# A change to a kernel

A Trainium2 kernel in Tile for eight cores. Each change is traced through the code before it is run; then its result is given, and at the end why.

## The inputs

From the reference program:

~~~python
kernel_name = 'mk_sandwich_d1_jaxref_r4_e3824c'
~~~

The reference program's inputs, by name, type and shape, before any split over the cores:

~~~text
L0_attn_x: bfloat16 [8, 1024, 512]
L0_attn_w_project: bfloat16 [1536, 512]
L0_attn_w_out: bfloat16 [512, 512]
L0_ffn_gate_w: bfloat16 [512, 64]
L0_ffn_bias: bfloat16 [64]
L0_ffn_w_gate: bfloat16 [64, 512, 192]
L0_ffn_w_up: bfloat16 [64, 512, 192]
L0_ffn_w_down: bfloat16 [64, 192, 512]
L0_ffn_ws_gate: bfloat16 [512, 192]
L0_ffn_ws_up: bfloat16 [512, 192]
L0_ffn_ws_down: bfloat16 [192, 512]
~~~

## The kernel

This version passes the check below. Parts that the changes do not touch are left out, as marked.

~~~python
import itertools
import ml_dtypes
import numpy as np
import concourse.bass as bass
from concourse import mybir
from concourse.kernels.custom_comms.mesh import (
    tile_mesh_allgather_device,
    tile_mesh_alltoall_device,
)
F32 = mybir.dt.float32
F16 = mybir.dt.float16
BF = mybir.dt.bfloat16
I32 = mybir.dt.int32
ALU = mybir.AluOpType
AF = mybir.ActivationFunctionType
AX = mybir.AxisListType
GROUPS = [list(range(8))]
CAP = 96
TAKE = (6, 6, 6, 4, 3, 2)
EPS = 1e-5
def input_shard_spec():
    cores = ("core_a", "core_b", "hbm")
    return {
        "L0_attn_x": (None, cores, None),
        "L0_ffn_w_gate": (cores, None, None),
        "L0_ffn_w_up": (cores, None, None),
        "L0_ffn_w_down": (cores, None, None),
    }
def _tables():
    i = np.arange(128)
    big = np.zeros((128, 4, 128), np.float32)
    big[:, 0] = np.eye(128)
    big[:, 1] = (i[:, None] <= i[None, :]).astype(np.float32)
    big[:, 2] = (i[:, None] < i[None, :]).astype(np.float32)
    big[:, 3, 0] = i
    big[:, 3, 64:128] = np.arange(64)[None, :] * CAP + 1
    pid = np.zeros((8, 16), np.float32)
    pid[:, 0:8] = np.eye(8)
    pid[:, 8:16] = (np.arange(8)[:, None] * 8 + np.arange(8)[None, :]) * 64
    iot = np.zeros((128, 144), np.float32)
    iot[:, 0:CAP] = np.arange(CAP)[None, :]
    iot[:, 96] = i * 128.0
    return big.reshape(128, 512), pid, np.eye(64, dtype=np.float16), iot.astype(np.float16)
def kernel(tc, ins, outs):
# ... lines 45 to 56 left out
    X2 = nc.dram_tensor("x2_rows", [8, 8, 128, 512], F16)
    CUM = nc.dram_tensor("cum_rows", [64, 64, 128], F16)
    YE = nc.dram_tensor("ye_rows", [8, 8, CAP, 512], BF)
    pid = nc.sync.partition_id()
    from contextlib import ExitStack
    with ExitStack() as es:
        pool = lambda **kw: es.enter_context(tc.tile_pool(**kw))
        cst = pool(name="cst", bufs=1)
        big = pool(name="big", bufs=3)
        ew = pool(name="ew", bufs=1)
        wk = pool(name="wk", bufs=2)
        sm = pool(name="sm", bufs=2)
        ptp = pool(name="ptp", bufs=3)
        gp = pool(name="gp", bufs=4)
        ps_s = pool(name="ps_s", bufs=2, space=bass.MemoryType.PSUM)
        ps_a = pool(name="ps_a", bufs=1, space=bass.MemoryType.PSUM)
        ps_m = pool(name="ps_m", bufs=2, space=bass.MemoryType.PSUM)
        def misc(shape, dt, name):
            return ps_m.tile(shape, dt, name=name, tag="misc")
        x_sb = cst.tile([128, 8, 512], BF, name="x_sb")
# ... lines 77 to 79 left out
                in_=x_in[2 * p : 2 * p + 2].rearrange("b t h -> t b h"),
            )
        t16 = cst.tile([128, 3, 128], F16, name="t16")
        nc.scalar.dma_start(out=t16[:], in_=d_b16[:, :].rearrange("p (a b) -> p a b", a=3))
        tbf = cst.tile([128, 128], BF, name="tbf")
        nc.scalar.dma_start(out=tbf[:], in_=d_bbf[:, :])
        wq_nat = cst.tile([64, 3, 512], BF, name="wq_nat")
        nc.scalar.dma_start(
            out=wq_nat[:],
            in_=w_project[:, :].rearrange("(t r) h -> r t h", t=3)[bass.ds(nc.scalar.partition_id() * 64, 64)],
        )
        wo_nat = cst.tile([128, 4, 512], BF, name="wo_nat", tag="wohsh")
        nc.scalar.dma_start(out=wo_nat[:], in_=w_out[:, :].rearrange("(a p) d -> p a d", p=128))
        t32 = cst.tile([128, 128], F32, name="t32")
        iot = cst.tile([128, 144], F16, name="iot")
        id16, tri_inc, tri_str = t16[:, 0, :], t16[:, 1, :], t16[:, 2, :]
        tri_lt = tri_str
        idbf = tbf[:, :]
        iota_p, e96 = t32[:, 0:1], t32[:, 64:128]
        pidt = cst.tile([128, 16], F32, name="pidt")
        esel = cst.tile([64, 8], F16, name="esel")
        bias_t = cst.tile([128, 64], BF, name="bias_t")
        gw = cst.tile([128, 4, 64], BF, name="gw")
        wsg = cst.tile([128, 4, 2, 192], BF, name="wsg")
        wsd = cst.tile([96, 2, 512], BF, name="wsd")
        def late_loads():
            nc.sync.dma_start(out=gw[:], in_=ins["L0_ffn_gate_w"][:, :].rearrange("(c p) e -> p c e", p=128))
            nc.sync.dma_start(out=bias_t[:], in_=ins["L0_ffn_bias"][:].partition_broadcast(128))
            nc.sync.dma_start(out=wsg[:, :, 0, :], in_=ins["L0_ffn_ws_gate"][:, :].rearrange("(c p) f -> p c f", p=128))
            nc.sync.dma_start(out=wsg[:, :, 1, :], in_=ins["L0_ffn_ws_up"][:, :].rearrange("(c p) f -> p c f", p=128))
            nc.sync.dma_start(out=t32[:], in_=d_big[:, 384:512])
            nc.sync.dma_start(out=iot[:], in_=d_iot[:, :])
            nc.sync.dma_start(out=pidt[:], in_=d_pid[bass.ds(pid, 1), :].partition_broadcast(128).rearrange("p a b -> p (a b)"))
            nc.sync.dma_start(out=esel[:], in_=d_eye[:, bass.ds(pid * 8, 8)])
            nc.sync.dma_start(out=wsd[:], in_=ins["L0_ffn_ws_down"][:, :].rearrange("(a p) d -> p a d", p=96))
        ones16 = cst.tile([128, 32], F16, name="ones16")
        nc.vector.memset(ones16[:], 1.0)
        zeros64 = cst.tile([64, 16], F32, name="zeros64")
        nc.vector.memset(zeros64[:], 0.0)
        mhalf = cst.tile([128, 2], F32, name="mhalf")
        nc.gpsimd.memset(mhalf[:], -0.5)
        rcs = cst.tile([128, 8, 16], F32, name="rcs")
        XT = [big.tile([128, 8, 1024], F16, name=f"xt{p}", tag="big") for p in range(4)]
        def rstd_of(mv, n, name, pool_pow=False):
            r = sm.tile([128, n, 1], F32, name=name)
# ... lines 125 to 128 left out
            v = sm.tile([128, n, 1], F32, name=name + "_v")
            t = sm.tile([128, n, 1], F32, name=name + "_t")
            nc.vector.tensor_scalar_add(out=v[:], in0=mv[:, :, 1:2], scalar1=EPS)
            ri = r[:].bitcast(I32)
            nc.vector.tensor_scalar(out=ri, in0=v[:].bitcast(I32), scalar1=1, scalar2=None, op0=ALU.logical_shift_right)
            nc.vector.tensor_scalar(out=ri, in0=ri, scalar1=-1.0, scalar2=float(0x5F1FFFF9), op0=ALU.mult, op1=ALU.add)
            for c2, c1_ in ((0.703952253, 0.703952253 * 2.38924456), (0.5, 1.5)):
# ... lines 136 to 139 left out
        def stats(srcs, name, pool_pow=False):
            n = len(srcs)
            st = sm.tile([128, n, 6], F32, name=name + "_st")
            mv = sm.tile([128, n, 2], F32, name=name + "_mv")
            for b in range(n):
                nc.vector.bn_stats(out=st[:, b, :], in_=srcs[b])
                nc.vector.bn_aggr(out=mv[:, b, :], in_=st[:, b, :])
            return mv, rstd_of(mv, n, name + "_rs", pool_pow)
        def ln1_stats(lo, hi):
            st = sm.tile([128, hi - lo, 6], F32, name=f"l1s{lo}", bufs=1)
            mv = sm.tile([128, hi - lo, 2], F32, name=f"l1m{lo}", bufs=1)
            for b in range(lo, hi):
                nc.vector.bn_stats(out=st[:, b - lo, :], in_=x_sb[:, b, :])
                nc.vector.bn_aggr(out=mv[:, b - lo, :], in_=st[:, b - lo, :])
            return mv, rstd_of(mv, hi - lo, f"l1r{lo}")
        def ln1(p, mv, rs, o):
            xn = wk.tile([128, 2, 512], F16, name="xn", tag="h16", bufs=2)
            tp = misc([128, 2, 4, 128], F16, "xtp")
            mine = wk.tile([128, 2, 512], F16, name="mine", bufs=2)
            for b in range(2):
                nc.vector.tensor_scalar(
                    out=xn[:, b, :], in0=x_sb[:, 2 * p + b, :], scalar1=mv[:, o + b, 0:1], scalar2=rs[:, o + b, :],
                    op0=ALU.subtract, op1=ALU.mult,
                )
                for c in range(4):
                    nc.tensor.transpose(tp[:, b, c, :], xn[:, b, c * 128 : (c + 1) * 128], id16)
            nc.scalar.copy(mine[:, 0], tp[:, 0].rearrange("p c t -> p (c t)"))
            nc.vector.tensor_copy(mine[:, 1], tp[:, 1].rearrange("p c t -> p (c t)"))
            tile_mesh_allgather_device(
                tc, XT[p][:], mine[:].rearrange("p b f -> p (b f)"), "R p f -> S p R f", replica_groups=GROUPS, stream="x"
            )
        wT = cst.tile([128, 4, 3, 64], BF, name="wT")
        woT = cst.tile([128, 8, 512], BF, name="woT")
        def prep_weights():
            tp = misc([128, 4, 3, 64], BF, "wtp")
            for c in range(4):
                for t in range(3):
                    nc.tensor.transpose(tp[:, c, t, :], wq_nat[:, t, c * 128 : (c + 1) * 128], idbf[0:64, 0:64])
            nc.scalar.copy(wT[:], tp[:])
        def prep_wout():
            for r2 in range(4):
                tp = misc([128, 2, 4, 128], BF, "wotp")
                for i in range(2):
                    r = 2 * r2 + i
                    for o in range(4):
                        for half in range(2):
                            nc.tensor.transpose(
                                tp[64 * half : 64 * half + 64, i, o, :],
                                wo_nat[:, o, r * 64 : (r + 1) * 64], idbf,
                            )
                nc.vector.tensor_copy(
                    woT[:, 2 * r2 : 2 * r2 + 2, :], tp[:].rearrange("p i o t -> p i (o t)")
                )
        def qkv(p, res):
            xv = XT[p][:].rearrange("p r (b c t) -> p r b c t", b=2, c=4)
            qk = [wk.tile([128, 1024], F16, name=f"qk{t}") for t in range(2)]
            v = wk.tile([128, 2, 8, 64], F16, name="v")
            res.extend(qk + [v])
            def proj(t, half):
                ps = misc([128, 512], F32, "qkps")
                for c in range(4):
                    for b in range(2):
                        nc.tensor.matmul(
                            ps[64 * b : 64 * b + 64, :], lhsT=wT[:, c, t, :],
                            rhs=xv[:, 4 * half : 4 * half + 4, b, c, :],
                            start=(c == 0), stop=(c == 3),
                        )
                nc.scalar.copy(qk[t][:, half * 512 : (half + 1) * 512], ps[:])
            proj(0, 0)
            yield
            proj(1, 0)
            yield
            for half in range(2):
                ps = misc([128, 2, 4, 64], F32, "vps")
                for b in range(2):
                    for r in range(4):
                        for c in range(4):
                            nc.tensor.matmul(
                                ps[:, b, r, :], lhsT=xv[:, 4 * half + r, b, c, :], rhs=wT[:, c, 2, :],
                                start=(c == 0), stop=(c == 3),
                            )
                nc.vector.tensor_copy(v[:, :, 4 * half : 4 * half + 4], ps[:])
                yield
            proj(0, 1)
            yield
            proj(1, 1)
            yield
        def attention(p, res, oXs):
            qT, kT, v = res
            oT = wk.tile([128, 1024], F16, name="oT", bufs=1)
            steps = [(qc, j) for qc in range(2) for j in range(4 * qc + 4)]
            acc = {}
            def scores(qc, j):
                q0 = max(128 * j, 512 * qc)
                w = 512 * (qc + 1) - q0
                pt = ptp.tile([128, 4, 512], F16, name="pt")
                for pr in range(2):
                    s_ps = ps_s.tile([128, 2, 512], F32, name="s_ps")
# ... lines 238 to 253 left out
            def values(qc, j, pt, c0, w):
                last = 4 * qc + 3
                if j == 0:
                    acc["o"] = ps_a.tile([128, 512], F32, name="o_ps")
                    acc["l"] = ps_a.tile([128, 512], F32, name="l_ps")
# ... lines 259 to 272 left out
                if j == last:
                    lt = wk.tile([128, 16, 32], F32, name="lt", tag="f32")
# ... lines 275 to 277 left out
                    rb = wk.tile([128, 16, 32], F32, name="rb", tag="f32")
                    nc.vector.tensor_copy(rb[:], rc.to_broadcast([128, 16, 32]))
                    rl = wk.tile([128, 512], F32, name="rl", tag="f32")
# ... lines 281 to 292 left out
            oX = wk.tile([128, 8, 128], F16, name="oX", bufs=1)
# ... lines 294 to 297 left out
        def attention_safe(p, res, oXs):
            qT, kT, v = res
            oT = wk.tile([128, 1024], F16, name="oT", bufs=1)
            scale = float(1.0 / np.sqrt(32.0))
            for qc in range(2):
                o_ps = ps_a.tile([128, 512], F32, name="o_ps")
                l_ps = ps_a.tile([128, 512], F32, name="l_ps")
                for bh in range(4):
                    hs = slice(32 * bh, 32 * bh + 32)
                    for qt in range(4):
                        q0 = 512 * qc + 128 * qt
                        n = q0 // 128 + 1
                        s_ps = ps_s.tile([128, 2, 512], F32, name="s_ps")
# ... lines 311 to 321 left out
                        nm = sm.tile([128, 1], F32, name="nm")
                        nc.vector.tensor_reduce(out=nm[:], in_=sv[:, 0 : 128 * n], axis=AX.X, op=ALU.max)
                        nc.vector.tensor_scalar(out=nm[:], in0=nm[:], scalar1=-scale, scalar2=None, op0=ALU.mult)
                        pn = ptp.tile([128, 4, 512], F16, name="pn", tag="pt")
# ... lines 326 to 346 left out
                rl = wk.tile([128, 512], F32, name="rl", tag="f32")
# ... lines 348 to 350 left out
            oX = wk.tile([128, 8, 128], F16, name="oX", bufs=1)
            tile_mesh_alltoall_device(
                tc, oX[:], oT[:].rearrange("p (s t) -> p s t", s=8), replica_groups=GROUPS, stream="o"
            )
            oXs.append(oX)
        t_sb = cst.tile([128, 8, 512], F32, name="t_sb")
        c1 = cst.tile([128, 8], F32, name="c1")
        inc = cst.tile([64, 64], F32, name="inc")
        exc = cst.tile([64, 64], F32, name="exc")
        slot_i = cst.tile([128, 8, 6], I32, name="slot_i")
        w_k = cst.tile([128, 8, 6], F32, name="w_k")
        kf = cst.tile([128, 8, 8], F32, name="kf")
        def post(p, oXs, xo, routed):
            oX = oXs[0]
            aps = [misc([128, 512], F32, "a_ps") for _ in range(2)]
            for r in range(8):
                for b in range(2):
                    nc.tensor.matmul(
                        aps[b][:], lhsT=oX[64 * b : 64 * b + 64, r, :], rhs=woT[64 * b : 64 * b + 64, r, :],
                        start=(r == 0), stop=(r == 7),
                    )
            mv, rs = stats([a[:] for a in aps], "l2", p < 2)
            nc.vector.tensor_tensor(
                out=c1[:, 2 * p : 2 * p + 2].unsqueeze(2), in0=mv[:, :, 0:1], in1=rs[:], op=ALU.mult
            )
            for b in range(2):
                nc.vector.scalar_tensor_tensor(
                    out=t_sb[:, 2 * p + b, :], in0=aps[b][:], scalar=rs[:, b, :], in1=x_sb[:, 2 * p + b, :],
                    op0=ALU.mult, op1=ALU.add,
                )
            yield from norm2(p, xo, routed)
        def norm2(p, xo, routed):
            mv2, rs2 = stats([t_sb[:, 2 * p + b, :] for b in range(2)], "l3", p < 2)
            xn2 = wk.tile([128, 2, 512], F16, name="xn2", tag="h16", bufs=2)
# ... lines 385 to 393 left out
            yield -4
            tp = misc([128, 4, 2, 128], F16, "x2tp")
            for b in range(2):
                for c in range(4):
                    nc.tensor.transpose(tp[:, c, b, :], xn2[:, b, c * 128 : (c + 1) * 128], id16)
            xn2T = wk.tile([128, 4, 2, 128], F16, name="xn2T", bufs=1)
            nc.vector.tensor_copy(xn2T[:], tp[:])
            xo.append(xn2T)
            yield -1
        def router(p, xo, ro):
            xn2T = xo[0]
            lg = misc([128, 2, 64], F32, "lg")
            for b in range(2):
                for c in range(4):
                    nc.tensor.matmul(lg[:, b, :], lhsT=xn2T[:, c, b, :], rhs=gw[:, c, :], start=(c == 0), stop=(c == 3))
            sc = sm.tile([128, 2, 64], F32, name="sc")
            nc.scalar.activation(out=sc[:], in_=lg[:], func=AF.Tanh, scale=0.5)
            nc.vector.tensor_scalar(out=sc[:], in0=sc[:], scalar1=0.5, scalar2=0.5, op0=ALU.mult, op1=ALU.add)
            sb = sm.tile([128, 2, 64], F32, name="sb")
            nc.vector.tensor_tensor(out=sb[:], in0=sc[:], in1=bias_t[:].unsqueeze(1).to_broadcast([128, 2, 64]), op=ALU.add)
            g4 = sb[:].rearrange("p b (g i) -> p (b g) i", i=8)
            hi1 = sm.tile([128, 16, 4], F32, name="hi1")
            lo1 = sm.tile([128, 16, 4], F32, name="lo1")
            V = nc.vector.tensor_tensor
            V(out=hi1[:], in0=g4[:, :, 0:4], in1=g4[:, :, 4:8], op=ALU.max)
            V(out=lo1[:], in0=g4[:, :, 0:4], in1=g4[:, :, 4:8], op=ALU.min)
            n = 4
            hi, lo = hi1, lo1
            while n > 1:
                n //= 2
                h2 = sm.tile([128, 16, n], F32, name=f"hi_{n}")
                l2 = sm.tile([128, 16, n], F32, name=f"lo_{n}")
                m2 = sm.tile([128, 16, n], F32, name=f"mi_{n}")
                V(out=h2[:], in0=hi[:, :, 0:n], in1=hi[:, :, n : 2 * n], op=ALU.max)
                V(out=m2[:], in0=hi[:, :, 0:n], in1=hi[:, :, n : 2 * n], op=ALU.min)
                V(out=l2[:], in0=lo[:, :, 0:n], in1=lo[:, :, n : 2 * n], op=ALU.max)
                V(out=l2[:], in0=l2[:], in1=m2[:], op=ALU.max)
                hi, lo = h2, l2
            gs = sm.tile([128, 2, 8], F32, name="gs")
            V(out=gs[:].rearrange("p b g -> p (b g)").unsqueeze(2), in0=hi[:], in1=lo[:], op=ALU.add)
            cmp = sm.tile([128, 2, 8, 8], F32, name="cmp")
            V(
# ... lines 436 to 438 left out
            pen = sm.tile([128, 2, 8], F32, name="pen")
            nc.vector.tensor_reduce(out=pen[:].unsqueeze(3), in_=cmp[:], axis=AX.X, op=ALU.add)
            nc.vector.tensor_scalar(out=pen[:], in0=pen[:], scalar1=3.5, scalar2=-1e30, op0=ALU.is_gt, op1=ALU.mult)
            tmp = sm.tile([128, 2, 64], F32, name="tmp")
            V(
                out=tmp[:].rearrange("p b (g i) -> p (b g) i", i=8), in0=g4,
                in1=pen[:].rearrange("p b g -> p (b g)").unsqueeze(2).to_broadcast([128, 16, 8]), op=ALU.add,
            )
            top = sm.tile([128, 2, 8], F32, name="top")
            for b in range(2):
                nc.vector.max(out=top[:, b, :], in_=tmp[:, b, :])
            sel = sm.tile([128, 2, 64], F16, name="sel")
            V(out=sel[:], in0=tmp[:], in1=top[:, :, 5:6].to_broadcast([128, 2, 64]), op=ALU.is_ge)
            yield -3
            cps = misc([64, 2, 128], F32, "cps")
            for b in range(2):
                nc.tensor.matmul(cps[:, b, :], lhsT=sel[:, b, :], rhs=tri_inc, start=True, stop=True)
            cum = sm.tile([64, 2, 128], F16, name="cum")
            nc.vector.tensor_copy(cum[:], cps[:])
            cumX = sm.tile([64, 8, 256], F16, name="cumX", bufs=1)
            tile_mesh_allgather_device(
                tc, cumX[:], cum[:].rearrange("p b t -> p (b t)"), "R p f -> S p R f", replica_groups=GROUPS, stream="c"
            )
            ro.append((sc, sel, tmp, top, cumX))
            yield -3
        def totals(p, ro):
            cumX = ro[0][4]
            V = nc.vector.tensor_tensor
            cv = cumX[:].rearrange("p r (b t) -> p b r t", b=2)
            for b in range(2):
                nc.sync.dma_start(out=CUM[:, 16 * p + 8 * b : 16 * p + 8 * b + 8, :], in_=cv[:, b])
            tot = sm.tile([64, 16], F32, name="tot")
            nc.vector.tensor_copy(tot[:].rearrange("p (b r) -> p b r", b=2), cv[:, :, :, 127])
            sl = slice(16 * p, 16 * p + 16)
            nc.vector.tensor_tensor_scan(
                out=inc[:, sl], data0=tot[:], data1=zeros64[:],
                initial=(0.0 if p == 0 else inc[:, 16 * p - 1 : 16 * p]), op0=ALU.add, op1=ALU.add,
            )
            V(out=exc[:, sl], in0=inc[:, sl], in1=tot[:], op=ALU.subtract)
            yield
        def slots(p, ro):
            sc, sel, tmp, top, _ = ro[0]
            V = nc.vector.tensor_tensor
            sl = slice(16 * p, 16 * p + 16)
            wv = sm.tile([128, 2, 64], F32, name="wv")
            V(out=wv[:], in0=sc[:], in1=sel[:], op=ALU.mult)
            ws = sm.tile([128, 2, 1], F32, name="ws")
            nc.vector.tensor_reduce(out=ws[:], in_=wv[:], axis=AX.X, op=ALU.add)
            nc.vector.reciprocal(ws[:], ws[:])
            for b in range(2):
                nc.vector.tensor_scalar(out=wv[:, b], in0=wv[:, b], scalar1=ws[:, b], scalar2=2.5, op0=ALU.mult, op1=ALU.mult)
            yield
            ob = sm.tile([64, 2, 8], F32, name="ob")
            V(
                out=ob[:], in0=exc[:, sl].rearrange("p (b r) -> p b r", b=2),
                in1=pidt[0:64, 0:8].unsqueeze(1).to_broadcast([64, 2, 8]), op=ALU.mult,
            )
            obr = sm.tile([64, 2, 1], F32, name="obr")
            nc.vector.tensor_reduce(out=obr[:], in_=ob[:], axis=AX.X, op=ALU.add)
            ob16 = sm.tile([64, 2], F16, name="ob16")
            nc.vector.tensor_scalar_min(out=ob16[:].unsqueeze(2), in0=obr[:], scalar1=1024.0)
            obb = sm.tile([64, 2, 128], F16, name="obb")
            nc.vector.tensor_copy(obb[:], ob16[:].unsqueeze(2).to_broadcast([64, 2, 128]))
            pps = misc([128, 2, 64], F32, "pps")
            for b in range(2):
                nc.tensor.matmul(pps[:, b, :], lhsT=tri_str, rhs=sel[:, b, :], start=True, stop=False)
                nc.tensor.matmul(pps[:, b, :], lhsT=obb[:, b, :], rhs=id16[0:64, 0:64], start=False, stop=True)
            vld = sm.tile([128, 2, 64], F32, name="vld")
            nc.vector.tensor_scalar(out=vld[:], in0=pps[:], scalar1=float(CAP) - 0.5, scalar2=None, op0=ALU.is_lt)
            V(out=wv[:], in0=wv[:], in1=vld[:], op=ALU.mult)
            key = sm.tile([128, 2, 64], F32, name="key")
            V(out=key[:], in0=pps[:], in1=e96.unsqueeze(1).to_broadcast([128, 2, 64]), op=ALU.add)
            V(out=vld[:], in0=vld[:], in1=sel[:], op=ALU.mult)
            V(out=key[:], in0=key[:], in1=vld[:], op=ALU.mult)
            for b in range(2):
                nc.vector.max(out=kf[:, 2 * p + b, :], in_=key[:, b, :])
            kp = kf[:, 2 * p : 2 * p + 2, 0:6]
            nc.vector.tensor_scalar(
                out=slot_i[:, 2 * p : 2 * p + 2, :], in0=kp, scalar1=1.0, scalar2=0.0, op0=ALU.subtract, op1=ALU.max
            )
            yield
            eq = sm.tile([128, 2, 6, 64], F32, name="eq", bufs=1)
            V(
                out=eq[:], in0=key[:].unsqueeze(2).to_broadcast([128, 2, 6, 64]),
                in1=kp.unsqueeze(3).to_broadcast([128, 2, 6, 64]), op=ALU.is_equal,
            )
            yield
            V(out=eq[:], in0=eq[:], in1=wv[:].unsqueeze(2).to_broadcast([128, 2, 6, 64]), op=ALU.mult)
            nc.vector.tensor_reduce(out=w_k[:, 2 * p : 2 * p + 2, :].unsqueeze(3), in_=eq[:], axis=AX.X, op=ALU.add)
            yield
        def glu(dst, g_ap, u_ap, shape, tag):
            th = wk.tile(shape, F32, name="th" + tag, bufs=1)
            nc.scalar.activation(out=th[:], in_=g_ap, func=AF.Tanh, scale=0.5)
            h1 = th
            nc.vector.scalar_tensor_tensor(out=h1[:], in0=th[:], scalar=1.0, in1=g_ap, op0=ALU.add, op1=ALU.mult)
            nc.vector.scalar_tensor_tensor(out=dst, in0=h1[:], scalar=0.5, in1=u_ap, op0=ALU.mult, op1=ALU.mult)
        def shared_h(p, xo):
            xn2T = xo[0]
            for ft in range(2):
                ps = misc([96, 2, 256], F32, "shp")
                for gu in range(2):
                    for c in range(4):
                        nc.tensor.matmul(
                            ps[:, gu, :], lhsT=wsg[:, c, gu, 96 * ft : 96 * ft + 96],
                            rhs=xn2T[:, c].rearrange("p b t -> p (b t)"), start=(c == 0), stop=(c == 3),
                        )
                glu(hsh[:, p, ft].rearrange("p b t -> p (b t)"), ps[:, 0], ps[:, 1], [96, 256], "s")
                yield
        xgT = cst.tile([128, 8, 4, CAP], F16, name="xgT")
        def dispatch(nt):
            S = CAP
            cumt = cst.tile([64, 8, 128], F16, name="cumt")
            nc.sync.dma_start(out=cumt[0:nt], in_=CUM[bass.ds(pid * 8, 8), 0:nt, :].rearrange("e i t -> i e t"))
            i16 = sm.tile([64, 2, nt], F16, name="i16")
            nc.vector.tensor_scalar_min(out=i16[:, 0, :], in0=exc[:, 0:nt], scalar1=1024.0)
            nc.vector.tensor_scalar_min(out=i16[:, 1, :], in0=inc[:, 0:nt], scalar1=1024.0)
            bps = misc([nt, 2, 8], F32, "bps")
            for a in range(2):
                nc.tensor.matmul(bps[:, a, :], lhsT=i16[:, a, :], rhs=esel[:], start=True, stop=True)
            ei = sm.tile([nt, 2, 8], F16, name="ei")
            nc.vector.tensor_copy(ei[:], bps[:])
            te = sm.tile([nt, 8, 2], F16, name="te")
            nc.vector.tensor_copy(te[:, :, 0], iot[0:nt, 96:97].to_broadcast([nt, 8]))
            nc.vector.tensor_copy(te[:, :, 1], bps[:, 0, :])
            oh = cst.tile([64, 8, S], F16, name="oh")
            oh2 = cst.tile([64, 8, S], F16, name="oh2")
            io = iot[0:nt, 0:S].unsqueeze(1).to_broadcast([nt, 8, S])
            nc.vector.tensor_tensor(
                out=oh[0:nt], in0=io, in1=ei[:, 0, :].unsqueeze(2).to_broadcast([nt, 8, S]), op=ALU.is_ge
            )
            nc.vector.tensor_tensor(
                out=oh2[0:nt], in0=io, in1=ei[:, 1, :].unsqueeze(2).to_broadcast([nt, 8, S]), op=ALU.is_ge
            )
            nc.vector.tensor_tensor(out=oh[0:nt], in0=oh[0:nt], in1=oh2[0:nt], op=ALU.subtract)
            yield -2
            tps = misc([S, 8, 2], F32, "tps")
            for j in range(8):
                nc.tensor.matmul(tps[:, j, :], lhsT=oh[0:nt, j, :], rhs=te[:, j, :], start=True, stop=True)
            need = sm.tile([S, 8], F32, name="need")
            nc.vector.tensor_scalar(
                out=need[:].unsqueeze(2), in0=tps[:, :, 1:2], scalar1=-1.0, scalar2=iota_p[0:S], op0=ALU.mult, op1=ALU.add
            )
            tb = sm.tile([S, 8], F32, name="tb")
            nc.vector.tensor_copy(tb[:].unsqueeze(2), tps[:, :, 0:1])
            cnt = sm.tile([S, 8], F32, name="cnt")
            for h in range(2):
                cp = misc([S, 4, 128], F32, "cp")
                for i in range(4):
                    j = 4 * h + i
                    nc.tensor.matmul(cp[:, i, :], lhsT=oh[0:nt, j, :], rhs=cumt[0:nt, j, :], start=True, stop=True)
                for i in range(4):
                    j = 4 * h + i
                    jk = sm.tile([S, 128], F16, name="jk")
                    nc.vector.tensor_scalar(
                        out=jk[:], in0=cp[:, i, :], scalar1=need[:, j : j + 1], scalar2=0.0, op0=ALU.is_le, op1=ALU.add,
                        accum_out=cnt[:, j : j + 1],
                    )
            nc.vector.tensor_tensor(out=cnt[:], in0=cnt[:], in1=tb[:], op=ALU.add)
            tok = sm.tile([S, 8], I32, name="tok")
            nc.vector.tensor_scalar_min(out=tok[:], in0=cnt[:], scalar1=float(nt * 128 - 1))
            xg = cst.tile([S, 8, 512], F16, name="xg", tag="xgye")
            xflat = X2[:, :, :, :].rearrange("b r t h -> (b r t) h")
            for j in range(8):
                nc.gpsimd.indirect_dma_start(
                    out=xg[:, j, :], out_offset=None, in_=xflat,
                    in_offset=bass.IndirectOffsetOnAxis(ap=tok[:, j : j + 1], axis=0),
                )
            yield -3
            for j2 in range(4):
                tp = misc([128, 2, 4, 128], F16, "xgtp")
                for i in range(2):
                    for c in range(4):
                        nc.tensor.transpose(
                            tp[:, i, c, 0:S], xg[:, 2 * j2 + i, c * 128 : (c + 1) * 128], id16[0:S, 0:S]
                        )
                nc.vector.tensor_copy(xgT[:, 2 * j2 : 2 * j2 + 2], tp[:, :, :, 0:S])
                yield -1
        wts = []
        def load_weights(part):
            if part == 0:
                wd = big.tile([96, 8, 2, 512], BF, name="wd", tag="big")
                wga = big.tile([128, 5, 2, 4, 192], BF, name="wga", tag="big")
                wgb = ew.tile([128, 3, 2, 4, 192], BF, name="wgb")
                wts.extend([wd, wga, wgb])
            wd, wga, wgb = wts
            for j in range(8):
                wgu = wga[:, j] if j < 5 else wgb[:, j - 5]
                nc.sync.dma_start(out=wgu[:, 0], in_=ins["L0_ffn_w_gate"][j].rearrange("(c p) f -> p c f", p=128))
                nc.sync.dma_start(out=wgu[:, 1], in_=ins["L0_ffn_w_up"][j].rearrange("(c p) f -> p c f", p=128))
                nc.sync.dma_start(out=wd[:, j], in_=ins["L0_ffn_w_down"][j].rearrange("(a p) d -> p a d", p=96))
        def experts():
            ye = cst.tile([CAP, 8, 512], BF, name="ye", tag="xgye")
            wd, wga, wgb = wts
            hs = {}
            def up(j):
                wgu = wga[:, j] if j < 5 else wgb[:, j - 5]
                ps = misc([96, 2, 2, CAP], F32, "eps")
                for gu in range(2):
                    for ft in range(2):
                        for c in range(4):
                            nc.tensor.matmul(
                                ps[:, gu, ft, :], lhsT=wgu[:, gu, c, 96 * ft : 96 * ft + 96], rhs=xgT[:, j, c, :],
                                start=(c == 0), stop=(c == 3),
                            )
                hs[j] = wk.tile([96, 2, CAP], BF, name="he")
                glu(hs[j][:], ps[:, 0], ps[:, 1], [96, 2, CAP], "e")
            def down(j):
                dp = misc([CAP, 512], F32, "dps")
                for ft in range(2):
                    nc.tensor.matmul(dp[:], lhsT=hs[j][:, ft, :], rhs=wd[:, j, ft, :], start=(ft == 0), stop=(ft == 1))
                nc.scalar.copy(ye[:, j, :], dp[:])
                if j % 2 == 1:
                    tile_mesh_allgather_device(
                        tc, YE[:, j - 1 : j + 1, :, :], ye[:, j - 1 : j + 1, :], "R p j f -> S R j p f",
                        replica_groups=GROUPS, stream="y",
                    )
            up(0)
            yield
            for j in range(8):
                if j < 7:
                    up(j + 1)
                    yield
                down(j)
                yield
        def gathers(ti, n):
            yflat = YE[:, :, :, :].rearrange("r j s h -> (r j s) h")
            g = big.tile([128, 2, 6, 512], BF, name="g", tag="big") if ti % 2 == 0 else gtiles[0]
            gtiles[:] = [g]
            for k in range(n):
                nc.gpsimd.indirect_dma_start(
                    out=g[:, ti % 2, k, :], out_offset=None, in_=yflat,
                    in_offset=bass.IndirectOffsetOnAxis(ap=slot_i[:, ti, k : k + 1], axis=0),
                )
            return g
        gtiles = []
        def final(ti, n, g=None):
            p, b = divmod(ti, 2)
            fin = wk.tile([128, 512], BF, name="fin", bufs=3)
            yp = misc([128, 512], F32, "yp")
            for ft in range(2):
                nc.tensor.matmul(
                    yp[:], lhsT=hsh[:, p, ft, b, :], rhs=wsd[:, ft, :], start=(ft == 0), stop=(ft == 1 and n == 0),
                )
            for k in range(n):
                dk = gp.tile([128, 128], F16, name="dk")
                nc.vector.tensor_scalar_mul(out=dk[:], in0=id16, scalar1=w_k[:, ti, k : k + 1])
                nc.tensor.matmul(yp[:], lhsT=dk[:], rhs=g[:, b, k, :], start=False, stop=(k == n - 1))
            mv, rs = stats([yp[:]], "l4")
            cc = sm.tile([128, 1], F32, name="cc")
            nc.vector.scalar_tensor_tensor(
                out=cc[:], in0=mv[:, 0, 0:1], scalar=rs[:, 0, :], in1=c1[:, ti : ti + 1], op0=ALU.mult, op1=ALU.add
            )
            u = wk.tile([128, 512], F32, name="u", tag="f32")
            nc.vector.scalar_tensor_tensor(
                out=u[:], in0=yp[:], scalar=rs[:, 0, :], in1=t_sb[:, ti, :], op0=ALU.mult, op1=ALU.add
            )
            nc.vector.tensor_scalar(out=fin[:], in0=u[:], scalar1=cc[:], scalar2=None, op0=ALU.subtract)
            yield
            outX = cst.tile([128, 8, 512], BF, name="outX", tag="xgye")
            tile_mesh_allgather_device(
                tc, outX[:], fin[:], "R p f -> S p R f", replica_groups=GROUPS, stream="f"
            )
            nc.sync.dma_start(out=out[ti].rearrange("(r t) h -> t r h", t=128), in_=outX[:])
            yield
        def guard(bad):
            mm = sm.tile([128, 2], F32, name="mm", bufs=1)
            rv = rcs[:].rearrange("p a b -> p (a b)")
            nc.vector.tensor_reduce(out=mm[:, 0:1], in_=rv, axis=AX.X, op=ALU.min)
            nc.vector.tensor_reduce(out=mm[:, 1:2], in_=rv, axis=AX.X, op=ALU.max)
            nc.vector.tensor_scalar(out=mm[:, 0:1], in0=mm[:, 0:1], scalar1=1.0 / 30000.0, scalar2=None, op0=ALU.is_ge)
            ok = sm.tile([128, 2], F16, name="ok", bufs=1)
            nc.vector.scalar_tensor_tensor(
                out=ok[:, 0:1], in0=mm[:, 1:2], scalar=1000.0, in1=mm[:, 0:1], op0=ALU.is_le, op1=ALU.mult
            )
            kk = sm.tile([128, 4], F32, name="kk", bufs=1)
            nc.vector.tensor_scalar(out=kk[:, 0:1], in0=kf[:, 3, 4:5], scalar1=0.5, scalar2=None, op0=ALU.is_le)
            for i, (b, k) in enumerate(((4, 3), (5, 2))):
                nc.vector.scalar_tensor_tensor(
                    out=kk[:, i + 1 : i + 2], in0=kf[:, b, k : k + 1], scalar=0.5, in1=kk[:, i : i + 1],
                    op0=ALU.is_le, op1=ALU.mult,
                )
            nc.vector.tensor_copy(ok[:, 1:2], kk[:, 2:3])
            nc.vector.scalar_tensor_tensor(
                out=ok[0:64, 1:2], in0=inc[:, 47:48], scalar=CAP - 0.5, in1=kk[0:64, 2:3], op0=ALU.is_ge, op1=ALU.mult
            )
            fp = misc([1, 2, 16], F32, "fps")
            nc.tensor.matmul(fp[:, 0, :], lhsT=ok[:, 0:1], rhs=ones16[:, 0:16], start=True, stop=True)
            nc.tensor.matmul(fp[:, 1, :], lhsT=ok[:, 1:2], rhs=ones16[:, 0:16], start=True, stop=True)
            fs = sm.tile([1, 2, 16], F32, name="fs", bufs=1)
            nc.vector.tensor_copy(fs[:], fp[:])
            fX = sm.tile([1, 8, 32], F32, name="fX", bufs=1)
            tile_mesh_allgather_device(
                tc, fX[:], fs[:].rearrange("p a b -> p (a b)"), "R p f -> S p R f", replica_groups=GROUPS, stream="g"
            )
            yield -4
            lo = sm.tile([1, 2], F32, name="lo", bufs=1)
            nc.vector.tensor_reduce(
                out=lo[:].unsqueeze(2), in_=fX[:].rearrange("p r (a b) -> p a r b", a=2)[:, :, :, 0], axis=AX.X, op=ALU.min
            )
            nc.vector.tensor_scalar(out=lo[:], in0=lo[:], scalar1=127.5, scalar2=None, op0=ALU.is_lt)
            nc.vector.scalar_tensor_tensor(
                out=bad[:], in0=lo[:, 0:1], scalar=2.0, in1=lo[:, 1:2], op0=ALU.mult, op1=ALU.add
            )
            yield
        def whole_again():
# ... lines 744 to 746 left out
            for p in range(4):
                XT[p] = big.tile([128, 8, 1024], F16, name=f"xt{p}", tag="big")
                if p == 0:
                    ln1(0, *m0, 0)
                else:
                    ln1(p, *m1, 2 * p - 2)
                r_, o_, x_, q_ = [], [], [], []
                run(qkv(p, r_), attention_safe(p, r_, o_), post(p, o_, x_, True), router(p, x_, q_), totals(p, q_))
                run(slots(p, q_), shared_h(p, x_))
            experts_again()
        def experts_again():
            wts.clear()
            load_weights(0)
            run(dispatch(64), experts())
            for ti in range(8):
                run(final(ti, 6, gathers(ti, 6)))
        def route_rest():
            x_, q_ = [], []
            run(norm2(3, x_, True), router(3, x_, q_), totals(3, q_), slots(3, q_))
            experts_again()
        step = [0]
        lanes = []
        def pri(gen, off):
            while True:
                with tc.high_priority(off):
                    r = next(gen, "end")
                if r == "end":
                    return
                yield r
        def until(n):
            yield n
        def lane(rate, *gens):
            lanes.append([rate, 0.0, 0, itertools.chain(*gens)])
        def advance(lane_):
            r = next(lane_[3], "end")
            if r == "end":
                lanes.remove(lane_)
                return False
            if r is not None:
                lane_[2] = step[0] - r if r < 0 else r
            return True
        def weave(main):
            for _ in main:
                for la in list(lanes):
                    la[1] = min(la[1] + la[0], max(la[0], 1.0) + 1.0)
                    while la[1] >= 1.0 and la[2] <= step[0]:
                        la[1] -= 1.0
                        if not advance(la):
                            break
                step[0] += 1
        def drain():
            while lanes:
                for la in list(lanes):
                    advance(la)
        def run(*gens):
            for _ in itertools.chain(*gens):
                pass
        res = [[] for _ in range(4)]
        oXs = [[] for _ in range(4)]
        xo = [[] for _ in range(4)]
        ro = [[] for _ in range(4)]
        gs = {}
        bad = sm.tile([1, 1], I32, name="bad", bufs=1)
        def gather_all():
            for ti, n in enumerate(TAKE):
                gs[ti] = gathers(ti, n)
                yield
        def finals():
            for ti, n in enumerate(TAKE):
                yield from final(ti, n, gs[ti])
        engines = {mybir.EngineType.Pool, mybir.EngineType.SP, mybir.EngineType.PE}
        HP = 400
        with tc.manual_schedule(engines=engines):
# ... lines 820 to 829 left out
            hsh = cst.tile([96, 4, 2, 2, 128], BF, name="hsh", tag="wohsh")
            lane(1, qkv(1, res[1]))
            weave(attention(0, res[0], oXs[0]))
            lane(2, until(12 + 2), pri(post(0, oXs[0], xo[0], True), HP), pri(router(0, xo[0], ro[0]), HP), shared_h(0, xo[0]), pri(totals(0, ro[0]), HP))
            lane(0.7, qkv(2, res[2]))
            weave(attention(1, res[1], oXs[1]))
            load_weights(0)
            lane(
                2, until(24 + 2), pri(post(1, oXs[1], xo[1], True), HP), pri(router(1, xo[1], ro[1]), HP),
                shared_h(1, xo[1]), pri(totals(1, ro[1]), HP), slots(0, ro[0]),
            )
            lane(0.7, qkv(3, res[3]))
            weave(attention(2, res[2], oXs[2]))
            lane(
                2, until(36 + 2), pri(post(2, oXs[2], xo[2], True), HP), pri(router(2, xo[2], ro[2]), HP),
                slots(1, ro[1]), pri(totals(2, ro[2]), HP), pri(dispatch(48), HP), shared_h(2, xo[2]), slots(2, ro[2]),
                pri(experts(), HP),
            )
            weave(attention(3, res[3], oXs[3]))
            drain()
            lane(1, pri(gather_all(), HP))
            lane(1, post(3, oXs[3], xo[3], False), shared_h(3, xo[3]), final(6, 0), final(7, 0))
            lane(1, guard(bad))
            drain()
            lane(1, finals())
            drain()
        rv = nc.values_load(bad[0:1, 0:1], min_val=0, max_val=3)
        with tc.If(rv >= 2):
            whole_again()
        with tc.If(rv == 1):
            route_rest()
~~~

## The check

Each version is built for the chip and then run in the instruction-level simulator with its race detector on. The run must end, and the outputs must be finite and agree with the reference within bounds. A version can fail by a data race, a semaphore race, a deadlock, NaN or inf, wrong values, a read of memory that it has not written, or a refusal by the build. The simulator fills memory that was never written with NaN and refuses most reads of bytes that still belong to an earlier tile. Tile gives a tile its slot at its first write; tiles of one tag take their slots in the order in which the code first writes them, while other ready work may be reordered; a deadlock over slots is found when the kernel is built. The race detector takes semaphore waits and drains, with what follows from them, as order. Queue order serves between TensorE's matmuls and transposes, except in the row-tile case below; on another engine it does not order a compute instruction's write after an earlier compute instruction's read, whatever the distance. It also counts as data races, when nothing orders them, two engines on one PSUM bank and 32-partition quadrant, reads included; two matmuls from different row tiles of one tiling mode into one bank and quadrant; and two Pool instructions in which different Q7 cores both read or both write the same 16 partitions, the cores being counted from each operand's start partition. A wait on an engine's compute instruction covers its earlier compute instructions. Most reads of SBUF or PSUM bytes last written under another tensor's name are refused, padding included.

## Change 1, to the kernel above

~~~diff
--- before.py
+++ after.py
@@ -16,7 +16,7 @@
 AX = mybir.AxisListType
 GROUPS = [list(range(8))]
 CAP = 96
-TAKE = (6, 6, 6, 4, 3, 2)
+TAKE = (6, 6, 6, 3, 3, 2)
 EPS = 1e-5
 def input_shard_spec():
     cores = ("core_a", "core_b", "hbm")
@@ -83,7 +83,7 @@
         nc.scalar.dma_start(out=t16[:], in_=d_b16[:, :].rearrange("p (a b) -> p a b", a=3))
         tbf = cst.tile([128, 128], BF, name="tbf")
         nc.scalar.dma_start(out=tbf[:], in_=d_bbf[:, :])
-        wq_nat = cst.tile([64, 3, 512], BF, name="wq_nat")
+        wq_nat = cst.tile([64, 3, 512], BF, name="wq_nat", tag="wq_oh")
         nc.scalar.dma_start(
             out=wq_nat[:],
             in_=w_project[:, :].rearrange("(t r) h -> r t h", t=3)[bass.ds(nc.scalar.partition_id() * 64, 64)],
@@ -155,7 +155,7 @@
         def ln1(p, mv, rs, o):
             xn = wk.tile([128, 2, 512], F16, name="xn", tag="h16", bufs=2)
             tp = misc([128, 2, 4, 128], F16, "xtp")
-            mine = wk.tile([128, 2, 512], F16, name="mine", bufs=2)
+            mine = wk.tile([128, 2, 512], F16, name="mine", tag="fin", bufs=4)
             for b in range(2):
                 nc.vector.tensor_scalar(
                     out=xn[:, b, :], in0=x_sb[:, 2 * p + b, :], scalar1=mv[:, o + b, 0:1], scalar2=rs[:, o + b, :],
@@ -406,7 +406,7 @@
             for b in range(2):
                 for c in range(4):
                     nc.tensor.matmul(lg[:, b, :], lhsT=xn2T[:, c, b, :], rhs=gw[:, c, :], start=(c == 0), stop=(c == 3))
-            sc = sm.tile([128, 2, 64], F32, name="sc")
+            sc = sm.tile([128, 2, 64], F32, name="sc", bufs=3)
             nc.scalar.activation(out=sc[:], in_=lg[:], func=AF.Tanh, scale=0.5)
             nc.vector.tensor_scalar(out=sc[:], in0=sc[:], scalar1=0.5, scalar2=0.5, op0=ALU.mult, op1=ALU.add)
             sb = sm.tile([128, 2, 64], F32, name="sb")
@@ -447,7 +447,7 @@
             top = sm.tile([128, 2, 8], F32, name="top")
             for b in range(2):
                 nc.vector.max(out=top[:, b, :], in_=tmp[:, b, :])
-            sel = sm.tile([128, 2, 64], F16, name="sel")
+            sel = sm.tile([128, 2, 64], F16, name="sel", bufs=3)
             V(out=sel[:], in0=tmp[:], in1=top[:, :, 5:6].to_broadcast([128, 2, 64]), op=ALU.is_ge)
             yield -3
             cps = misc([64, 2, 128], F32, "cps")
@@ -560,7 +560,7 @@
             te = sm.tile([nt, 8, 2], F16, name="te")
             nc.vector.tensor_copy(te[:, :, 0], iot[0:nt, 96:97].to_broadcast([nt, 8]))
             nc.vector.tensor_copy(te[:, :, 1], bps[:, 0, :])
-            oh = cst.tile([64, 8, S], F16, name="oh")
+            oh = cst.tile([64, 8, S], F16, name="oh", tag="wq_oh")
             oh2 = cst.tile([64, 8, S], F16, name="oh2")
             io = iot[0:nt, 0:S].unsqueeze(1).to_broadcast([nt, 8, S])
             nc.vector.tensor_tensor(
@@ -596,23 +596,16 @@
             nc.vector.tensor_tensor(out=cnt[:], in0=cnt[:], in1=tb[:], op=ALU.add)
             tok = sm.tile([S, 8], I32, name="tok")
             nc.vector.tensor_scalar_min(out=tok[:], in0=cnt[:], scalar1=float(nt * 128 - 1))
-            xg = cst.tile([S, 8, 512], F16, name="xg", tag="xgye")
+            xg = cst.tile([S, 8, 512], F16, name="xg")
             xflat = X2[:, :, :, :].rearrange("b r t h -> (b r t) h")
             for j in range(8):
                 nc.gpsimd.indirect_dma_start(
                     out=xg[:, j, :], out_offset=None, in_=xflat,
                     in_offset=bass.IndirectOffsetOnAxis(ap=tok[:, j : j + 1], axis=0),
                 )
-            yield -3
-            for j2 in range(4):
-                tp = misc([128, 2, 4, 128], F16, "xgtp")
-                for i in range(2):
-                    for c in range(4):
-                        nc.tensor.transpose(
-                            tp[:, i, c, 0:S], xg[:, 2 * j2 + i, c * 128 : (c + 1) * 128], id16[0:S, 0:S]
-                        )
-                nc.vector.tensor_copy(xgT[:, 2 * j2 : 2 * j2 + 2], tp[:, :, :, 0:S])
-                yield -1
+            xgs[:] = [xg]
+            yield
+        xgs = []
         wts = []
         def load_weights(part):
             if part == 0:
@@ -627,9 +620,21 @@
                 nc.sync.dma_start(out=wgu[:, 1], in_=ins["L0_ffn_w_up"][j].rearrange("(c p) f -> p c f", p=128))
                 nc.sync.dma_start(out=wd[:, j], in_=ins["L0_ffn_w_down"][j].rearrange("(a p) d -> p a d", p=96))
         def experts():
-            ye = cst.tile([CAP, 8, 512], BF, name="ye", tag="xgye")
+            ye = cst.tile([CAP, 8, 512], BF, name="ye")
+            xg = xgs[0]
             wd, wga, wgb = wts
             hs = {}
+            def turn(j2):
+                tp = ps_s.tile([128, 2, 4, 128], F16, name="xgtp", tag="s_ps")
+                for i in range(2):
+                    for c in range(4):
+                        nc.tensor.transpose(
+                            tp[:, i, c, 0:CAP], xg[:, 2 * j2 + i, c * 128 : (c + 1) * 128], id16[0:CAP, 0:CAP]
+                        )
+                if j2 % 2:
+                    nc.vector.tensor_copy(xgT[:, 2 * j2 : 2 * j2 + 2], tp[:, :, :, 0:CAP])
+                else:
+                    nc.scalar.copy(xgT[:, 2 * j2 : 2 * j2 + 2], tp[:, :, :, 0:CAP])
             def up(j):
                 wgu = wga[:, j] if j < 5 else wgb[:, j - 5]
                 ps = misc([96, 2, 2, CAP], F32, "eps")
@@ -643,18 +648,22 @@
                 hs[j] = wk.tile([96, 2, CAP], BF, name="he")
                 glu(hs[j][:], ps[:, 0], ps[:, 1], [96, 2, CAP], "e")
             def down(j):
-                dp = misc([CAP, 512], F32, "dps")
+                dp = ps_a.tile([CAP, 512], F32, name="dps", tag=("o_ps", "l_ps")[j % 2])
                 for ft in range(2):
                     nc.tensor.matmul(dp[:], lhsT=hs[j][:, ft, :], rhs=wd[:, j, ft, :], start=(ft == 0), stop=(ft == 1))
                 nc.scalar.copy(ye[:, j, :], dp[:])
-                if j % 2 == 1:
+                lo = {1: 0, 3: 2, 5: 4, 6: 6, 7: 7}.get(j)
+                if lo is not None:
                     tile_mesh_allgather_device(
-                        tc, YE[:, j - 1 : j + 1, :, :], ye[:, j - 1 : j + 1, :], "R p j f -> S R j p f",
+                        tc, YE[:, lo : j + 1, :, :], ye[:, lo : j + 1, :], "R p j f -> S R j p f",
                         replica_groups=GROUPS, stream="y",
                     )
+            turn(0)
             up(0)
             yield
             for j in range(8):
+                if j % 2 == 0 and j < 6:
+                    turn(j // 2 + 1)
                 if j < 7:
                     up(j + 1)
                     yield
@@ -671,9 +680,10 @@
                 )
             return g
         gtiles = []
+        outs_n = [0]
         def final(ti, n, g=None):
             p, b = divmod(ti, 2)
-            fin = wk.tile([128, 512], BF, name="fin", bufs=3)
+            fin = wk.tile([128, 512], BF, name="fin", tag="fin", bufs=4)
             yp = misc([128, 512], F32, "yp")
             for ft in range(2):
                 nc.tensor.matmul(
@@ -694,7 +704,11 @@
             )
             nc.vector.tensor_scalar(out=fin[:], in0=u[:], scalar1=cc[:], scalar2=None, op0=ALU.subtract)
             yield
-            outX = cst.tile([128, 8, 512], BF, name="outX", tag="xgye")
+            outX = (
+                cst.tile([128, 8, 512], BF, name="outXa", tag="xg") if outs_n[0] % 2 == 0
+                else ew.tile([128, 8, 512], BF, name="outXb", tag="wgb")
+            )
+            outs_n[0] += 1
             tile_mesh_allgather_device(
                 tc, outX[:], fin[:], "R p f -> S p R f", replica_groups=GROUPS, stream="f"
             )
@@ -711,7 +725,7 @@
                 out=ok[:, 0:1], in0=mm[:, 1:2], scalar=1000.0, in1=mm[:, 0:1], op0=ALU.is_le, op1=ALU.mult
             )
             kk = sm.tile([128, 4], F32, name="kk", bufs=1)
-            nc.vector.tensor_scalar(out=kk[:, 0:1], in0=kf[:, 3, 4:5], scalar1=0.5, scalar2=None, op0=ALU.is_le)
+            nc.vector.tensor_scalar(out=kk[:, 0:1], in0=kf[:, 3, 3:4], scalar1=0.5, scalar2=None, op0=ALU.is_le)
             for i, (b, k) in enumerate(((4, 3), (5, 2))):
                 nc.vector.scalar_tensor_tensor(
                     out=kk[:, i + 1 : i + 2], in0=kf[:, b, k : k + 1], scalar=0.5, in1=kk[:, i : i + 1],
@@ -836,22 +850,21 @@
             load_weights(0)
             lane(
                 2, until(24 + 2), pri(post(1, oXs[1], xo[1], True), HP), pri(router(1, xo[1], ro[1]), HP),
-                shared_h(1, xo[1]), pri(totals(1, ro[1]), HP), slots(0, ro[0]),
+                shared_h(1, xo[1]), pri(totals(1, ro[1]), HP),
             )
             lane(0.7, qkv(3, res[3]))
             weave(attention(2, res[2], oXs[2]))
             lane(
                 2, until(36 + 2), pri(post(2, oXs[2], xo[2], True), HP), pri(router(2, xo[2], ro[2]), HP),
-                slots(1, ro[1]), pri(totals(2, ro[2]), HP), pri(dispatch(48), HP), shared_h(2, xo[2]), slots(2, ro[2]),
-                pri(experts(), HP),
+                shared_h(2, xo[2]), pri(totals(2, ro[2]), HP), pri(dispatch(48), HP),
             )
             weave(attention(3, res[3], oXs[3]))
             drain()
-            lane(1, pri(gather_all(), HP))
-            lane(1, post(3, oXs[3], xo[3], False), shared_h(3, xo[3]), final(6, 0), final(7, 0))
-            lane(1, guard(bad))
+            lane(1, slots(0, ro[0]), slots(1, ro[1]), slots(2, ro[2]), guard(bad))
+            lane(1, pri(experts(), HP), pri(gather_all(), HP))
+            lane(1, post(3, oXs[3], xo[3], False), shared_h(3, xo[3]))
             drain()
-            lane(1, finals())
+            lane(1, final(6, 0), final(7, 0), finals())
             drain()
         rv = nc.values_load(bad[0:1, 0:1], min_val=0, max_val=3)
         with tc.If(rv >= 2):
~~~

### Trace

1. Hunks in order.
 - `TAKE[3]` goes 4→3.
 - `wq_nat` gets cst tag `wq_oh`.
 - `mine` gets wk tag `fin`, 4 buffers.
 - `sc` and `sel` get 3 buffers.
 - `oh` gets tag `wq_oh`.
 - `xg` leaves `xgye`; dispatch loses its transposes and stores `xgs`.
 - `ye` has its own tag; `turn` does the transposes in ps_s tag `s_ps`.
 - `dps` moves to ps_a tags `o_ps`/`l_ps`; the `y` allgathers become five.
 - `fin` has 4 buffers; `outX` alternates between cst tag `xg` and ew tag `wgb`.
 - `guard` reads `kf[:, 3, 3:4]`.
 - `slots`, `experts`, `gather_all`, `guard` and the finals change lanes.

2. Does `TAKE[3] = 3` agree with guard? `gathers(3, 3)` uses k = 0, 1, 2, and the first unused key is `kf[:, 3, 3]`, which guard now tests. The later pairs (4,3) and (5,2) match TAKE 3 and 2. If a key exceeds 0.5, `bad` becomes 1 and `route_rest` recomputes. `final` runs `range(n)` with the same n, so g column 3 is not read for ti = 3.

3. `wq_oh`: wq_nat is 3·512·2 = 3072 B, oh is 8·96·2 = 1536 B, both on 64 partitions. The only printed reader of wq_nat is `prep_weights`, whose transposes feed wT; oh is first written in dispatch(48), far later. Would a fallback read wq_nat again? The printed `whole_again` calls qkv, which reads wT. Tile makes oh wait for the transposes.

4. `fin` tag: mine is 2048 B, fin 1024 B, four slots of 2048 B. Four `ln1` calls fill slots, and finals take them after release. Both mine halves are written before the allgather reads them; fin is written whole. The allgather is an accessor, so a slot waits for its send.

5. router(0), (1), (2) write three tiles of each, and slots(0..2) run in the second drain. Three buffers hold exactly that. Two would have made router(2)'s sc wait for slots(0), coded after it. The tuple also carries tmp and top (2 buffers) and cumX (1), but `sc, sel, tmp, top, _ = ro[0]` only names them; slots reads sc and sel alone. totals(p) reads cumX before the next router writes it: totals(0) precedes router(1) in lane order, totals(1) precedes router(2). In `route_rest`, router(3) takes a slot that is free again after slots(0..2).

6. Does dispatch(48) need anything that slots produced? It reads exc, inc, CUM, esel, iot, iota_p and X2, none of them written by slots. The moved slots leave it intact.

7. PSUM budget: s_ps is 2·512·4 = 4096 B, two banks, times 2 = 4 banks; o_ps and l_ps take 2; misc takes 2; total 8. xgtp is 2·4·128·2 = 2048 B and fits; dps is 2048 B on 96 partitions and fits a bank. No growth. A transpose writes 96 elements, even, from offsets that are multiples of 256 B, so the paired two-byte writing described by the Trainium skill (PSUM page) lands aligned. The copy reads only `0:CAP`, the written part.

8. turn schedule: turn(0) before up(0); j=0: turn(1) then up(1); j=1: up(2) uses row 2 from turn(1); j=2: turn(2), up(3); j=4: turn(3), up(5); j=6: up(7) uses row 7 from turn(3). Every xgT row has a writer first. Scalar and vector copies touch distinct row pairs, and Tile orders PE after them.

9. down: dp for j=0 on o_ps, j=1 on l_ps, j=2 on o_ps again after the copy into ye. he has two buffers: up(j+1) allocates while hs[j] lives, so two live. The gathers' groups: j=1 sends 0:2, j=3 sends 2:4, j=5 sends 4:6, j=6 sends 6:7, j=7 sends 7:8. All eight rows are sent once, into disjoint YE slices. The one-row slices keep three and four dims.

10. Can a gather precede its slot_i? Each slots generator yields four times, so three finish after 12 advances; experts yields 1 + 7 + 8 = 16 times. gather_all is first coded after all slots writes and all YE sends, so dependencies are recorded in the right direction. Big tag order is xt0..3, wga, wd, g0, g2, g4: g2 and g4 reuse wga and wd after up(7) and down(7), coded earlier. Three g tiles stay live until the finals, matching three slots.

11. Can PE order and misc slots form a cycle? In each piece (pps, eps, a_ps, x2tp, fps, yp, shp) the tile is filled and evacuated before a yield, so the two slots are never held across lanes. PE may stall on the alltoall that feeds oXs[3], yet that collective is coded in attention(3), before this drain.

12. outX: order is final 6 (xg), 7 (wgb), 0 (xg), 1 (wgb)... xg's last readers are turn(3)'s transposes, wgb's are up(7)'s matmuls, both coded before. outXb needs 8192 B; wgb is 3·2·4·192·2 = 9216 B. The third outX waits for the first's store to `out`. Remote writing into a reused slot relies on the collective's handshake, whose body is not printed; stream x already targets different XT tiles one after another. In the fallback, load_weights takes wgb again after the main outX is released.

13. finals: final(6) and final(7) read hsh p=3, t_sb and c1 from post(3) and shared_h(3), finished in the preceding drain. w_k for ti 0..5 comes from slots, also finished. guard reads kf 3, 4, 5 and inc 47 after slots(2) in its own lane; rcs comes from attention(3), already issued.

14. Space: growth is 8192 (xg, ye apart) − 1536 (oh) + 1024 (fin) + 512 + 256 = 8448 B. Printed tiles rounded to 32 B: cst 77120, big 49152, ew 9216, wk 37376, ptp 12288, gp 1024, sm about 25400; together about 211600 against roughly 212992 usable (the Trainium skill, SBUF page, gives about 208 KiB). The rows for cst are 57152 through xgT, then cumt 2048, oh2 1536, xg 8192, ye 8192. It fits by about 1.4 KB; tiles in the left-out lines could eat that, which the printed lines do not show. This remains the open risk.

15. Partly left out: attention, attention_safe, norm2, router, rstd_of, scores, values, whole_again; no guess is made there. The riskiest new access is slots reading sc and sel of p=0 after router(2), closed by `bufs=3`; next is outX over xg and wgb, closed by readers coded earlier. No fault follows from the printed lines; the tight space sum is the main doubt. The forecast is a pass.

Verdict before the run: it passes the check (chance of passing: 77 in 100).

### Result

The version passed the check.

## Why change 1 passed

A near version read memory that it had not written, or went out of bounds:

~~~text
concourse.bass_interp.WorkerFailure: Worker process crashed during simulation: 1 (exit code 1), 2 (exit code 1), 3 (exit code 1), 4 (exit code 1), 5 (exit code 1), 6 (exit code 1), 7 (exit code 1), 8 (exit code 1)
Worker 1 raised RuntimeError: Attempt to read data for sbuf tensor kf_168 (id: 35) accessed memory that's uninitialized
(The other workers' errors are in this exception's `raised`, and on stderr.)
~~~

From that version to this one:

~~~diff
--- before.py
+++ after.py
@@ -861,7 +861,7 @@
             weave(attention(3, res[3], oXs[3]))
             drain()
-            lane(1, slots(0, ro[0]), slots(1, ro[1]), slots(2, ro[2]))
+            lane(1, slots(0, ro[0]), slots(1, ro[1]), slots(2, ro[2]), guard(bad))
             lane(1, pri(experts(), HP), pri(gather_all(), HP))
-            lane(1, post(3, oXs[3], xo[3], False), shared_h(3, xo[3]), guard(bad))
+            lane(1, post(3, oXs[3], xo[3], False), shared_h(3, xo[3]))
             drain()
             lane(1, final(6, 0), final(7, 0), finals())
~~~

The decision is where `guard(bad)` stands. It reads `kf[:, 3, 3:4]`, then columns of `kf[:, 4]` and `kf[:, 5]`, and `inc[:, 47:48]`. `kf` is written only by `nc.vector.max(out=kf[:, 2 * p + b, :]` in `slots(p)`, after its first yield.

`drain()` ignores the step counts and advances each lane once per round. `slots` has four yields, so rows 2 and 3 are emitted in round 6, rows 4 and 5 in round 10. The line `lane(1, slots(0, ro[0]), slots(1, ro[1]), slots(2, ro[2]), guard(bad))` makes `guard` start in round 13, so every row it reads has an earlier writer and Tile adds the wait.

In the near version `guard(bad)` followed `post(3, ...)` and `shared_h(3, xo[3])`. By the printed yields, two each, it starts in round 5 (part of `norm2` is left out). Rows 3, 4 and 5 then have no earlier writer, and Tile has no write to wait for. The message names `kf_168` as "uninitialized"; it names no instruction, so row 3 is only the likely first read.

The rule comes from code and message together: a tile's write must be emitted before its read for the dependency to exist, and the simulator refuses a VectorE read of the unwritten bytes.

On a chip. No chip run of this version is shown, and a pass in the simulator leaves that open.

The trace in hindsight. The forecast was right. Step 13 decided it: `guard` reads kf 3, 4, 5 "after slots(2) in its own lane", which is exactly what the near version lacked. Step 10's count of four yields per `slots` supports it. No step that the forecast rests on is false; step 10 is loose in pairing `wga` with up(7), since `wgu = wga[:, j] if j < 5 else wgb[:, j - 5]` makes up(4) its last reader, and g2 is still coded after it. Step 15 ranked the `sc` and `sel` reuse and `outX` above this read, though the near run shows the `guard` order breaking. Step 12 rested on a collective's unprinted handshake, and step 14 left the unprinted tiles open; the passing build settles that space doubt, and the run settles the handshake for the simulator only.

To carry over. When generators are redistributed over lanes that `drain()` advances in turn, count the yields ahead of each moved reader and check that every row it reads, such as rows 3, 4 and 5 of `kf`, is written in an earlier round, by a lane ahead of it in the same round, or earlier in its own lane.
